# A change to a kernel

A Trainium2 kernel in raw Bass. Each change is traced through the code before it is run; then its result is given, and at the end why.

## The inputs

From the reference program:

~~~python
kernel_name = 'mk_decoder_postln_d2_seqx_r2_0e640f'
~~~

The reference program's inputs, by name, type and shape:

~~~text
x: float32 [8, 100, 512]
ctx_1024: float32 [8, 722, 512]
L0_attn_Wq: float32 [512, 512]
L0_attn_bq: float32 [512]
L0_attn_Wk: float32 [512, 512]
L0_attn_bk: float32 [512]
L0_attn_Wv: float32 [512, 512]
L0_attn_bv: float32 [512]
L0_attn_Wo: float32 [512, 512]
L0_attn_bo: float32 [512]
L0_xattn_WQ: float32 [512, 512]
L0_xattn_WK: float32 [512, 512]
L0_xattn_WV: float32 [512, 512]
L0_ffn_gate_w: float32 [512, 8]
L0_ffn_gate_b: float32 [8]
L0_ffn_w1: float32 [8, 512, 512]
L0_ffn_b1: float32 [8, 512]
L0_ffn_w2: float32 [8, 512, 512]
L0_ffn_b2: float32 [8, 512]
L0_ffn_w3: float32 [8, 512, 512]
L0_ffn_b3: float32 [8, 512]
L1_attn_Wq: float32 [512, 512]
L1_attn_Wk: float32 [512, 512]
L1_attn_Wv: float32 [512, 512]
L1_attn_Wo: float32 [512, 512]
L1_attn_W_down_kv: float32 [512, 128]
L1_attn_W_up_k: float32 [128, 512]
L1_attn_W_up_v: float32 [128, 512]
L1_xattn_Wq: float32 [1024, 512]
L1_xattn_bq: float32 [1024]
L1_xattn_Wk: float32 [1024, 512]
L1_xattn_bk: float32 [1024]
L1_xattn_Wv: float32 [1024, 512]
L1_xattn_bv: float32 [1024]
L1_xattn_Wo: float32 [512, 1024]
L1_xattn_bo: float32 [512]
L1_ffn_kernel: bfloat16 [512, 512]
L1_ffn_input_scale: float32 [1]
L1_ffn_kernel_scale: float32 [1]
L1_ffn_bias: bfloat16 [512]
~~~

## The kernel

This version passes the check below. Parts that the changes do not touch are left out, as marked.

~~~python
from contextlib import ExitStack
import numpy as np
import concourse.bass as bass
from concourse import mybir
ALU = mybir.AluOpType
ACT = mybir.ActivationFunctionType
AX = mybir.AxisListType
F32 = mybir.dt.float32
FR = mybir.dt.float32r
BF16 = mybir.dt.bfloat16
I32 = mybir.dt.int32
U32 = mybir.dt.uint32
P = 128
B, T, D = 8, 100, 512
S = 722
NH, HD = 16, 32
C = D // P
HPC = P // HD
N = B * T
HALF = N // 2
# ... lines 21 to 24 left out
E = 8
# ... lines 26 to 29 left out
XW = D + E
REGION = 896
MT = 20
SPARE = E * REGION
TOP = 229344
OWN = 8
ROWS = {"L0_attn_bq": 0, "L0_attn_bk": 1, "L0_attn_bv": 2, "L1_xattn_bq": 3, "L1_xattn_bk": 5,
        "L1_xattn_bv": 7, "L0_ffn_b1": 9, "L0_ffn_b2": 17, "L0_ffn_b3": 25}
NROWS = 33
# ... lines 39 to 61 left out
    earlier = (np.arange(T)[:, None] < np.arange(T)[None, :]).astype(f)
# ... lines 63 to 70 left out
        self.hi, self.lo = hi, lo
# ... lines 72 to 77 left out
        last = pe.matmul(out, a, b, start=(n == 0), stop=(n == len(products) - 1))
    return last
def program(nc, g, out):
    ctx = ExitStack()
    with ctx:
        def sb(name, shape, dt=F32, where=ctx):
            return where.enter_context(nc.sbuf_tensor(name, shape, dt))
        def pair(name, shape, where=ctx):
            return Pair(sb(name + "_hi", shape, FR, where), sb(name + "_lo", shape, FR, where))
# ... lines 87 to 89 left out
        def sem(name):
            held.append(nc.alloc_semaphore(name=name))
            return held[-1]
# ... lines 93 to 96 left out
        ps = ctx.enter_context(nc.psum_tensor("ps", [P, 8, 512], F32))
        ident = sb("ident", [P, P])
        identR = sb("identR", [P, P], FR)
        BT = sb("bias_turned", [P, C, NROWS])
# ... lines 101 to 155 left out
        def tile_job(products, dst, rows=P, cols=HALF, bias=None, scale=1.0):
            return (lambda pe, bank: emit_products(pe, bank, products),
                    lambda bank: bank[0:rows, 0:cols], dst, bias, scale)
        def flip_job(blocks, dst, rows=P, cols=512, bias=None):
# ... lines 160 to 165 left out
        def turn_weight(w, dst, nrow=C, ncol=C):
# ... lines 167 to 173 left out
        def project(wT, src, dst, bias=None, scale=1.0, kc=C, mc=C):
# ... lines 175 to 203 left out
        def fold_stage(name, chunks, a_rows, b_rows, dst, b_pair=None, extras=(), extra_jobs=()):
            where = ExitStack()
            RAW = 3
# ... lines 207 to 291 left out
            made, added, stat, aggr = (sem(f"{name}_{s}") for s in ("made", "added", "stat", "aggr"))
# ... lines 293 to 401 left out
        natural = lambda w, r=C: w.rearrange("(r p) i -> p r i", p=P)
# ... lines 403 to 411 left out
        ph = ExitStack()
# ... lines 413 to 422 left out
        nothing = sb("nothing", [P, XW], F32, wst)
# ... lines 424 to 428 left out
        for key, at in ROWS.items():
# ... lines 430 to 477 left out
        def value_jobs(srcT, w, dst, kc=C):
# ... lines 479 to 507 left out
        def attention_stage(name, q, k, v, yT, masked, decay, phase, rows_landed=None, plus=None, sync=None, share_at=None):
# ... lines 509 to 538 left out
            with nc.Block() as block:
# ... lines 540 to 559 left out
                    def turn(b, rs):
                        for r in rs:
                            key = ("w", b, r)
                            pe.wait_ge(ex, unit(b, r))
                            ring_free(pe, key)
                            for c in range(C):
                                mm = nc.tensor.transpose(bank(key)[0:T, c * T:(c + 1) * T],
                                                         E_[:, b % 2, r, c, :], ident[0:T, 0:T])
                            mm.then_inc(tp, 1)
# ... lines 569 to 667 left out
                def _(act):
# ... lines 669 to 680 left out
                    def keep(key):
                        kind, b, r = key
                        act.wait_ge(tp, at[key] + 1)
                        rows_ = T if kind == "w" else P
                        if kind == "w" and b >= 2 and r == 0:
                            act.wait_ge(summed, b - 1)
                        if kind == "s" and b >= 2:
                            act.wait_ge(yn, b - 1)
                        to = aT[:, b % 2, r, :, :] if kind == "w" else share[:, b % 2, :, :]
                        nc.scalar.activation(to, bank(key)[0:rows_, :].rearrange("p (c t) -> p c t", c=C),
                                             ACT.Identity).then_inc(kept, 1)
# ... lines 692 to 713 left out
        def rope_stage():
            made, biased, swapped, t1s, t2s, added = (sem("rope_" + s) for s in (
# ... lines 716 to 721 left out
            table = lambda t: t[:, :].unsqueeze(1).to_broadcast([P, HALF // T, T])
            by_batch = lambda a: a.rearrange("p (b t) -> p b t", t=T)
            with nc.Block() as block:
# ... lines 725 to 743 left out
                def _(act):
                    for n, (w, m, h, q) in enumerate(jobs):
# ... lines 746 to 748 left out
                        nc.scalar.activation(f[:, n % 4, :], ps[:, n % 4, 0:HALF], ACT.Identity,
                                             bias=brow("L0_attn_bq" if q else "L0_attn_bk")(m)).then_inc(biased, 1)
# ... lines 751 to 762 left out
                def _(dve):
                    nc.vector.tensor_copy(causal[:], causal_f.unsqueeze(1).to_broadcast([T, C, T])).then_inc(masked, 1)
                    for n, (w, m, h, q) in enumerate(jobs):
# ... lines 766 to 772 left out
                        to = (qf if q else kf)[:, m, h * HALF:(h + 1) * HALF]
# ... lines 774 to 777 left out
        RAWS = 5
# ... lines 779 to 781 left out
        ctx_landed = [[nc.alloc_semaphore(name=f"ctx{l}_landed{i}") for i in range(RAWS)] for l in range(2)]
        def load_context(sp, layer, b):
            whole = (KT - 1) * P
            landed = ctx_landed[layer][b % RAWS]
# ... lines 786 to 826 left out
        RING = 3
# ... lines 828 to 830 left out
        def context_rows(name, qT, aT_out, scale, phase):
# ... lines 832 to 836 left out
            landed = ctx_landed[0]
# ... lines 838 to 842 left out
            def tile_kept(eng, b, j):
# ... lines 844 to 847 left out
            with nc.Block() as block:
# ... lines 849 to 855 left out
                def _(pe):
                    def turn(b, js):
                        for j in js if b < B else ():
                            n = KT * b + j
                            if j == 0:
                                pe.wait_ge(landed[b % RAWS], 32 * (b // RAWS + 1))
                            if n >= RING:
                                tile_kept(pe, (n - RING) // KT, (n - RING) % KT)
                            for c in range(C):
                                mm = nc.tensor.transpose(ps[:, n % RING, c * P:c * P + keys(j)],
                                                         raw[b % RAWS][0:keys(j), j, c * P:(c + 1) * P],
                                                         ident[0:keys(j), 0:keys(j)])
                            mm.then_inc(turned, 1)
# ... lines 869 to 886 left out
                    def value(b, c):
# ... lines 888 to 891 left out
                        for j in range(KT):
                            mm = nc.tensor.matmul(ps[:, VB, c * T:(c + 1) * T],
                                                  raw[b % RAWS][0:keys(j), j, c * P:(c + 1) * P],
                                                  pT[0:keys(j), b % 2, j, :], start=j == 0, stop=j == KT - 1,
                                                  skip_group_check=True)
# ... lines 897 to 915 left out
                def _(act):
# ... lines 917 to 925 left out
                    def expo(b):
# ... lines 927 to 930 left out
                        nc.scalar.activation(pn[:, b % 2, :], scores_of(), ACT.Exp, bias=st[:, b % 2, 1:2], scale=scale,
                                             accum_out=st[:, b % 2, 2:3]).then_inc(ex, 1)
# ... lines 933 to 991 left out
        def context_columns(name, qT, aT_out, scale, phase, rowsum, qbk, rows_landed, beside):
# ... lines 993 to 998 left out
            landed = ctx_landed[1]
# ... lines 1000 to 1005 left out
            def tile_kept(eng, b, j):
# ... lines 1007 to 1009 left out
            with nc.Block() as block:
# ... lines 1011 to 1017 left out
                def _(pe):
                    def turn(b, js):
                        for j in js if b < B else ():
                            n = KT * b + j
                            if j == 0:
                                pe.wait_ge(landed[b % RAWS], 32 * (b // RAWS + 1))
                            if n >= RING:
                                tile_kept(pe, (n - RING) // KT, (n - RING) % KT)
                            for c in range(C):
                                mm = nc.tensor.transpose(ps[:, n % RING, c * P:c * P + keys(j)],
                                                         raw[b % RAWS][0:keys(j), j, c * P:(c + 1) * P],
                                                         ident[0:keys(j), 0:keys(j)])
                            mm.then_inc(turned, 1)
# ... lines 1031 to 1041 left out
                    def value(b, c):
# ... lines 1043 to 1046 left out
                        for j in range(KT):
                            mm = nc.tensor.matmul(ps[:, VB, c * T:(c + 1) * T],
                                                  raw[b % RAWS][0:keys(j), j, c * P:(c + 1) * P],
                                                  pT[0:keys(j), b % 2, j, :], start=j == 0, stop=j == KT - 1,
                                                  skip_group_check=True)
# ... lines 1052 to 1073 left out
                def _(act):
                    def keep(b, js):
                        for j in js if b < B else ():
                            if j in BY_DVE:
                                continue
                            act.wait_ge(turned, KT * b + j + 1)
                            if b >= 2 and j == 0:
                                act.wait_ge(scored, 2 * (b - 1))
                            nc.scalar.activation(ct[b % 2][:, :, j * P:j * P + keys(j)], tile_of(b, j),
                                                 ACT.Identity).then_inc(ct_act, 1)
                    def expo(b):
                        act.wait_ge(less, b + 1)
                        for j in range(KT):
                            ins = nc.scalar.activation(pk[:, b % 2, j, :], pk[:, b % 2, j, :], ACT.Exp,
                                                       bias=st[:, b % 2, 1, j:j + 1], scale=scale)
                        ins.then_inc(ex, 1)
                    def keep_a(b):
                        act.wait_ge(used, b + 1)
                        nc.scalar.activation(aT_out[:, :, b * T:(b + 1) * T],
                                             ps[:, VB, 0:C * T].rearrange("p (c t) -> p c t", c=C),
                                             ACT.Identity).then_inc(a_kept, 1)
# ... lines 1095 to 1107 left out
                def _(dve):
                    def keep(b, js):
                        for j in js if b < B else ():
                            if j not in BY_DVE:
                                continue
                            dve.wait_ge(turned, KT * b + j + 1)
                            if b >= 2 and j == BY_DVE[0]:
                                dve.wait_ge(scored, 2 * (b - 1))
                            nc.vector.tensor_copy(ct[b % 2][:, :, j * P:j * P + keys(j)], tile_of(b, j)
                                                  ).then_inc(ct_dve, 1)
                    def shift(b):
                        for i, rows_, j0, j1 in PARTS:
# ... lines 1120 to 1122 left out
                            nc.vector.tensor_tensor(
# ... lines 1124 to 1126 left out
                                ALU.add).then_inc(shifted, 1)
                        dve.wait_ge(shifted, 2 * (b + 1))
                        nc.vector.tensor_reduce(st[:, b % 2, 0, :], pk[:, b % 2], AX.X, ALU.max).then_inc(peak, 1)
                        dve.wait_ge(peak, b + 1)
                        nc.vector.tensor_scalar(st[:, b % 2, 1, :], st[:, b % 2, 0, :], -scale, None,
                                                ALU.mult).then_inc(less, 1)
                    def share(b):
# ... lines 1134 to 1136 left out
                        nc.vector.tensor_reduce(st[:, b % 2, 0, :], pk[:, b % 2], AX.X, ALU.add).then_inc(sums, 1)
# ... lines 1138 to 1140 left out
                        nc.vector.tensor_tensor(pT[:, b % 2], pk[:, b % 2],
                                                st[:, b % 2, 2, :].unsqueeze(2).to_broadcast([P, KT, T]),
                                                ALU.mult).then_inc(even, 1)
                    def count(b):
                        dve.wait_ge(summed, b + 1)
                        nc.vector.tensor_copy(rowsum[:, b:b + 1], ps[0:T, 5, 0:1]).then_inc(counted, 1)
# ... lines 1147 to 1174 left out
        rk, rv = (sb_at("l1_raw_" + n, [P, C, D], turned_at + 4 * C * D * i) for i, n in enumerate("kv"))
        rq_at = TOP - 4 * C * D
        rq = sb_at("l1_raw_q", [P, C, D], rq_at)
        rd, ru = (sb_at("l1_raw_" + n, [P, C, P], rq_at - 4 * C * P * (i + 1)) for i, n in enumerate(("down", "up_k")))
        rw = bo_rows[:].rearrange("p (c d) -> p c d", c=C)
# ... lines 1180 to 1182 left out
        chunked = lambda t: Pair(*(h[:, 0, :].rearrange("l (c d) -> l c d", c=C) for h in (t.hi, t.lo)))
        picks_at = rq_at - 4 * 2 * C * P - 4 * C * (HD + P)
        prep_at = picks_at - 4 * C * (D + 2 * LAT)
        sT = sb_at("l1_sT", [P, C, D], prep_at)
        wd = Pair(*(sb_at("l1_wd_" + half, [P, C, LAT], prep_at + 4 * C * (D + LAT * i), FR) for i, half in enumerate(("hi", "lo"))))
# ... lines 1188 to 1210 stand in the diff
        wq1 = sb_at("x1_wq", [P, HC, D], second_at)
        wk1 = (sb_at("x1_wk0", [P, C, D], second_at + 4 * HC * D), sb_at("x1_wk1", [P, C, D], xT_at + 4 * HC * D))
        woT = sb_at("x1_woT", [P, HC, D], turned_at)
        rows3 = sb_at("x1_rows", [3 * HD, D], shelf_at)
        in_wo1, in_wv1, in_wq1, in_wk1, in_decay, in_kv, in_qup = (nc.alloc_semaphore(name="x1_" + n) for n in (
            "in_wo", "in_wv", "in_wq", "in_wk", "in_decay", "in_kv", "in_qup"))
        PER = C * N // XW
        rows_own = sb_at("rows_own", [P, OWN, XW], shelf_at)
        def rows_of_tile(i):
            if i < OWN:
                return rows_own[:, i, :]
            half = xT.hi if i < OWN + PER else xT.lo
# ... lines 1223 to 1229 stand in the diff
        route = sb("route", [P, 4 * E * E + 2 * E + MT * (2 * E + 1)], F32, gt)
        early32, early = sb("earlier32", [T, T], F32, gt), sb("earlier", [T, T], BF16, gt)
        ones = sb("ones", [T, P], BF16, gt)
        lg = sb("logits", [E, B, T], F32, gt)
        gs = sb("gate_stat", [E, 3, B], F32, gt)
# ... lines 1235 to 1240 left out
        ind = sb("chosen", [T, B, E], F32, gt)
        indh = sb("chosen_half", [T, B, E], BF16, gt)
        spot = sb("spot", [T, B, E], F32, gt)
        spot2 = sb("spot2", [T, B, E], F32, gt)
        place = sb("place", [T, 2, B], F32, gt)
# ... lines 1246 to 1252 stand in the diff
                       ("expert", E), ("row", MT)):
            tables[key] = route[:, at0:at0 + n]
            at0 += n
        chain, mm_s, lg_s = sem("gate_chain"), sem("gate_mm"), sem("gate_act")
        routed = (nc.alloc_semaphore(name="in_route"), 32)
        assert nc.sbuf_base <= TOP - 4 * HC * D
        def fold_loads(sp):
            sp.dma_start(wo1[:], natural(g["L1_xattn_Wo"])).then_inc(in_wo1, 16)
# ... lines 1261 to 1264 left out
            for i in range(2):
                sp.dma_start(wk1[i][:], natural(g["L1_xattn_Wk"][i * C * P:(i + 1) * C * P, :])).then_inc(in_wk1, 16)
# ... lines 1267 to 1269 left out
        col = lambda key, k: BT[:, k % C, ROWS[key] + k // C:ROWS[key] + k // C + 1]
        folded, fold_kept = sem("folded"), sem("fold_kept")
        FOLD = ([("turn", c) for c in range(HC)] + [("n1", m) for m in range(C)] + [("rows", 0), ("m1", 0), ("cols", 0), ("bvo", 0)]
                + [("m1", m) for m in range(1, C)])
        fold_at = {u: n for n, u in enumerate(FOLD)}
# ... lines 1275 to 1281 stand in the diff
            @block.vector
            def _(dve):
                done = [0]
                def step(ins):
                    ins.then_inc(chain, 1)
                    done[0] += 1
                    dve.wait_ge(chain, done[0])
# ... lines 1289 to 1327 left out
                by = lambda t, n: t.rearrange("p (i e) -> p i e", e=n)
                dve.wait_ge(mm_s, 5)
                step(nc.vector.tensor_copy(count[:, 0, :], ps[:, 4, 0:E]))
                NS = REGION // P
                step(nc.vector.tensor_tensor(by(grid[:, 0:E * NS], NS),
# ... lines 1333 to 1351 stand in the diff
                step(nc.vector.tensor_reduce(tf[:, 2, :], tmp, AX.X, ALU.max))
                step(nc.vector.tensor_tensor(mine[:], across(tables["expert"], MT), down(tf[:, 2, :], MT), ALU.is_equal))
                step(nc.vector.scalar_tensor_tensor(tf[:, 3, :], tf[:, 2, :], float(REGION), tables["row"],
                                                    ALU.mult, ALU.add))
# ... lines 1356 to 1384 stand in the diff
                    mm = emit_products(nc.tensor, ps[0:E, h, 0:HALF],
                                       [(gw[:, k, :], xf[:, k, h * HALF:(h + 1) * HALF]) for k in range(C)])
                    mm.then_inc(mm_s, 1)
                def fold(*kinds):
                    for n in (fold_at[u] for u in kinds):
                        fold_one(n)
                def fold_one(n):
# ... lines 1392 to 1417 left out
                    elif kind == "cols":
                        pe.wait_ge(fold_kept, fold_at["rows", 0] + 1)
                        for i in range(2):
                            for c in range(C):
                                nc.tensor.matmul(bank[:, i * C + c:i * C + c + 1], rows3[:, c * P:(c + 1) * P],
                                                 ident[0:3 * HD, i * HD:i * HD + 1], start=True, stop=True,
                                                 skip_group_check=True)
# ... lines 1425 to 1454 left out
            def _(act):
                for h in range(2):
                    act.wait_ge(mm_s, h + 1)
                    nc.scalar.activation(lg[:, 4 * h:4 * h + 4, :].rearrange("e b t -> e (b t)"), ps[0:E, h, 0:HALF],
                                         ACT.Identity, bias=gb[:]).then_inc(lg_s, 1)
                act.wait_ge(chain, CH["sub"])
                nc.scalar.activation(lg[:], lg[:], ACT.Exp).then_inc(lg_s, 1)
                for n, (kind, m) in enumerate(FOLD):
                    act.wait_ge(folded, n + 1)
                    bank = fold_bank(n)
                    if kind == "rows":
                        to, src = rows3[:, :], bank[0:3 * HD, :]
                    elif kind == "cols":
                        nc.scalar.activation(aux[:], bank[:, 0:C], ACT.Identity)
                        nc.scalar.activation(uz[:], bank[:, C:2 * C], ACT.Identity)
                        to, src = bb[:], bank[:, 2 * C:2 * C + 1]
                    elif kind == "bvo":
                        to, src = bvo[:], bank
                    else:
                        to, src = {"turn": woT, "n1": n1, "m1": m1}[kind][:, m, :], bank
                    nc.scalar.activation(to, src, ACT.Identity).then_inc(fold_kept, 1)
# ... lines 1476 to 1484 stand in the diff
                    gather(sp, i)
            @block.gpsimd
            def _(pool):
                pool.wait_ge(cleared, 16)
                pool.wait_ge(chain, CH["placed"])
                for b in range(B):
                    for c in range(2):
                        nc.gpsimd.indirect_dma_start(
                            rows_dram, bass.IndirectOffsetOnAxis(places[:, c, b:b + 1], 0), xa[0:T, b, :], None
# ... lines 1494 to 1618 stand in the diff
                    elif 0 <= n - PREP_AT - 2 < len(PREP):
                        at = n - PREP_AT - 2
                        dve.wait_ge(prep_hi, at + 1)
# ... lines 1622 to 1634 stand in the diff
        in_picks, in_ro = nc.alloc_semaphore(name="in_picks"), (nc.alloc_semaphore(name="in_ro"), 16)
        def attention_loads(sp):
            sp.dma_start(picks[:], g["picks"]).then_inc(in_picks, 16)
            sp.dma_start(spreads[:], g["spreads"]).then_inc(in_picks, 16)
            sp.dma_start(ro[:], natural(g["L1_attn_Wo"])).then_inc(in_ro[0], 16)
# ... lines 1640 to 1646 stand in the diff
        ph.close()
        free_semaphores()
        PIECE = C * D // B
        k_tmp = [sb(f"k_quant{i}", [P, PIECE], F32, late) for i in range(2)]
# ... lines 1651 to 1654 left out
        ph = ExitStack()
# ... lines 1656 to 1670 left out
        def late_loads(sp):
            context_ahead(1, 2)(sp)
            sp.dma_start(bo_rows[:], g["L1_xattn_bo"].partition_broadcast(P)).then_inc(in_bo1, 16)
            sp.dma_start(kq[:].rearrange("p (c d) -> p c d", c=C), natural(g["L1_ffn_kernel"])).then_inc(in_f8[0], 16)
# ... lines 1675 to 1686 left out
        halves, ones = sem("m1_halves"), sem("ones1")
        def split_high(act):
            nc.scalar.activation(m1p.hi[:, :, :], m1[:], ACT.Identity).then_inc(halves, 1)
            nc.scalar.activation(uzp.hi[:, :, :], whole_u, ACT.Identity).then_inc(halves, 1)
        def split_low(dve):
            dve.wait_ge(halves, 1)
            nc.vector.tensor_tensor(m1p.lo[:, :, :], m1[:], m1p.hi[:, :, :].bitcast(F32), ALU.subtract).then_inc(halves, 1)
            dve.wait_ge(halves, 3)
            nc.vector.tensor_tensor(uzp.lo[:, :, :], whole_u, uzp.hi[:, :, :].bitcast(F32), ALU.subtract).then_inc(halves, 1)
# ... lines 1696 to 1698 left out
            nc.vector.tensor_tensor(sc_in[:, 2:3], sc_in[:, 0:1], sc_k[:, 0:1], ALU.mult).then_inc(ones, 1)
# ... lines 1700 to 1703 left out
        ph = ExitStack()
# ... lines 1705 to 1712 left out
        k_step = sem("kernel_step")
# ... lines 1714 to 1740 left out
        rounded, scaled_in, step_s, tps, cps, mms, evs, bss, wide, ident_s = (sem("f8_" + s) for s in (
# ... lines 1742 to 1746 left out
        with nc.Block() as block:
            @block.scalar
            def _(act):
                def scale_in(b):
                    nc.scalar.activation(x16[:, b, :], x[0:T, b, :], ACT.Identity).then_inc(rounded, 1)
# ... lines 1752 to 1756 left out
                for b in range(B):
                    act.wait_ge(tps, b + 1)
                    bank = ps[:, b % 2, :].bitcast(BF16)
                    nc.scalar.activation(xqT[:, :, b * T:(b + 1) * T],
                                         bank[:, 0:C * T].rearrange("p (c t) -> p c t", c=C),
                                         ACT.Identity).then_inc(cps, 1)
# ... lines 1763 to 1768 left out
            def _(dve):
                def finish(b):
                    dve.wait_ge(evs, b + 1)
                    nc.vector.tensor_tensor(y16[:, b, :], y16[:, b, :], bias16[0:T, :], ALU.add).then_inc(bss, 1)
# ... lines 1773 to 1849 left out
~~~

## The check

Each version is built for the chip and then run in the instruction-level simulator with its race detector on. The run must end, and the outputs must be finite and agree with the reference within bounds. A version can fail by a data race, a semaphore race, a deadlock, NaN or inf, wrong values, a read of memory that it has not written, or a refusal by the build. The simulator fills memory that was never written with NaN and refuses most reads of bytes that still belong to an earlier tile.

## Change 1, to the kernel above

~~~diff
--- before.py
+++ after.py
@@ -1188,23 +1188,23 @@
         ro = sb_at("l1_ro", [P, C, D], rq_at)
         ph = ExitStack()
         indT = sb("indT", [E, N], FR, ph)
-        Vn = pair("v_natural", [E, D], ph)
+        chosen_tile = sb("chosen_tile", [MT, N], FR, ph)
+        Vn = pair("v_natural", [MT, D], ph)
         ff = ExitStack()
         NL = 3
         w_at = nc.sbuf_base
-        w = sb("ffn_w", [P, 2, NL, C, D], F32, ff)
-        bias = sb("ffn_bias", [P, 2, NL, D], F32, ff)
+        SLOTS = 6
+        w = sb("ffn_w", [P, SLOTS, C, D], F32, ff)
         expert_w = [g[f"L0_ffn_w{i}"].rearrange("e (c p) o -> p e c o", p=P) for i in (1, 2, 3)]
-        expert_b = [g[f"L0_ffn_b{i}"] for i in (1, 2, 3)]
-        w_landed = [sem(f"ffn_landed{l}") for l in range(NL)]
-        WHOLE = 2 * 16
-        def load_layer(r, l, expert):
-            if r:
-                nc.sync.wait_ge(w_landed[l], WHOLE * r)
-            nc.sync.dma_start(w[:, r % 2, l, :, :], expert_w[l][:, bass.ds(expert, 1)].rearrange("p a c o -> p (a c) o")
-                              ).then_inc(w_landed[l], 16)
-            nc.sync.dma_start(bias[:, r % 2, l, :], expert_b[l][bass.ds(expert, 1), :].to_broadcast([P, D])
-                              ).then_inc(w_landed[l], 16)
+        units = [(t - l, l) for t in range(MT + NL - 1) for l in range(NL) if 0 <= t - l < MT]
+        unit_at = {u: n for n, u in enumerate(units)}
+        w_landed = [sem(f"ffn_landed{s}") for s in range(SLOTS)]
+        def expert_of(sp, i):
+            return sp.value_load(table[0:1, 0, i:i + 1], min_val=0, max_val=E - 1)
+        def load_unit(sp, n, expert):
+            i, l = units[n]
+            sp.dma_start(w[:, n % SLOTS, :, :], expert_w[l][:, bass.ds(expert, 1)].rearrange("p a c o -> p (a c) o")
+                         ).then_inc(w_landed[n % SLOTS], 16)
         second_at = w_at + 4 * NL * C * D
         wo1 = sb_at("x1_wo", [P, C, 2 * D], xT_at)
         wv1 = sb_at("x1_wv", [P, HC, D], TOP - 4 * HC * D)
@@ -1223,7 +1223,9 @@
             at = (i - OWN) % PER * XW
             return half[:, :, :].rearrange("p c n -> p (c n)")[:, at:at + XW].bitcast(F32)
         places = sb("places", [T, 2, B], U32, ff)
-        table = sb("tile_table", [P, 5, MT], I32, ff)
+        table = sb("tile_table", [P, 2, MT], I32, ff)
+        bsel = sb("tile_bias", [P, C, MT, NL], F32, ff)
+        mineT = sb("tile_expert_turned", [E, MT], FR, ff)
         mine = sb("tile_expert", [P, MT, E], F32, ff)
         scattered = sem("rows_scattered")
         gt = ExitStack()
@@ -1246,7 +1248,9 @@
         count = sb("count", [P, 5, E], F32, gt)
         grid = sb("grid", [P, MT * E], F32, gt)
         grid2 = sb("grid2", [P, MT * E], F32, gt)
-        tf = sb("tile_f", [P, 6, MT], F32, gt)
+        tf = sb("tile_f", [P, 4, MT], F32, gt)
+        picked = sb("picked_bias", [P, MT, NL, E], F32, gt)
+        turning = sb("turning", [E, MT, E], F32, gt)
         tables = {}
         at0 = 0
         for key, n in (("base", E), ("steps", E * (REGION // P)), ("before", E * E), ("tile", MT * E),
@@ -1275,7 +1279,7 @@
         fold_bank = lambda n: ps[:, (7, 0, 1)[n % 3], :]
         gathered = [sem(f"rows_gathered{i}") for i in range(MT)]
         def gather(sp, i):
-            row = sp.value_load(table[0:1, 2, i:i + 1], min_val=0, max_val=SPARE)
+            row = sp.value_load(table[0:1, 1, i:i + 1], min_val=0, max_val=SPARE)
             sp.dma_start(rows_of_tile(i), rows_dram[bass.ds(row, P), :]).then_inc(gathered[i], 16)
         with nc.Block() as block:
             CH = {}
@@ -1333,19 +1337,16 @@
                                              count[:, 0, :].unsqueeze(2).to_broadcast([P, E, NS]),
                                              by(tables["steps"], NS), ALU.is_gt))
                 step(nc.vector.tensor_reduce(count[:, 1, :], by(grid[:, 0:E * NS], NS), AX.X, ALU.add))
-                tiles_of, begin, full, rank = (count[:, n, :] for n in range(1, 5))
+                tiles_of, begin, full = (count[:, n, :] for n in range(1, 4))
                 square = by(grid[:, 0:E * E], E)
                 across = lambda t, n=E: t.unsqueeze(1).to_broadcast([P, n, E])
                 down = lambda t, n: t.unsqueeze(2).to_broadcast([P, n, E])
                 step(nc.vector.tensor_scalar(full, tiles_of, 1.0, None, ALU.min))
                 step(nc.vector.tensor_tensor(square, by(tables["before"], E), across(tiles_of), ALU.mult))
                 step(nc.vector.tensor_reduce(begin, square, AX.X, ALU.add))
-                step(nc.vector.tensor_tensor(square, by(tables["before"], E), across(full), ALU.mult))
-                step(nc.vector.tensor_reduce(rank, square, AX.X, ALU.add))
                 opened, tmp = by(grid[:, :], E), by(grid2[:, :], E)
                 step(nc.vector.tensor_tensor(opened, across(begin, MT), by(tables["tile"], E), ALU.is_le))
                 step(nc.vector.tensor_tensor(opened, opened, across(full, MT), ALU.mult))
-                step(nc.vector.tensor_reduce(tf[:, 0, :], opened, AX.X, ALU.add))
                 step(nc.vector.tensor_tensor(tmp, opened, across(begin, MT), ALU.mult))
                 step(nc.vector.tensor_reduce(tf[:, 1, :], tmp, AX.X, ALU.max))
                 step(nc.vector.tensor_tensor(tmp, opened, across(tables["expert"], MT), ALU.mult))
@@ -1356,29 +1357,21 @@
                 step(nc.vector.scalar_tensor_tensor(tf[:, 3, :], tf[:, 1, :], float(-P), tf[:, 3, :],
                                                     ALU.mult, ALU.add))
                 step(nc.vector.tensor_scalar(tf[:, 3, :], tf[:, 3, :], float(SPARE), None, ALU.min))
-                same = by(grid2[:, 0:E * E], E)
-                step(nc.vector.tensor_tensor(same, across(rank), down(tables["expert"], E), ALU.is_equal))
-                step(nc.vector.tensor_tensor(same, same, across(full), ALU.mult))
-                step(nc.vector.tensor_tensor(square, same, across(tables["expert"]), ALU.mult))
-                step(nc.vector.tensor_reduce(tf[:, 4, 0:E], square, AX.X, ALU.add))
-                step(nc.vector.tensor_tensor(same, across(rank), down(tables["expert"], E), ALU.is_le))
-                step(nc.vector.tensor_tensor(same, same, across(tiles_of), ALU.mult))
-                step(nc.vector.tensor_reduce(tf[:, 5, 0:E], same, AX.X, ALU.add))
-                step(nc.vector.tensor_tensor(full, tables["expert"],
-                                             tf[:, 0, MT - 1:MT].to_broadcast([P, E]), ALU.subtract))
-                step(nc.vector.tensor_scalar(full, full, -1.0, float(MT), ALU.is_ge, ALU.mult))
-                step(nc.vector.tensor_tensor(tf[:, 5, 0:E], tf[:, 5, 0:E], full, ALU.add))
-                step(nc.vector.tensor_scalar(tf[:, 5, 0:E], tf[:, 5, 0:E], float(MT), None, ALU.min))
-                nc.vector.tensor_scalar(table[:, 0, :], tf[:, 0, :], float(WHOLE), None, ALU.mult)
-                nc.vector.tensor_copy(table[:, 2:3, :], tf[:, 3:4, :])
-                nc.vector.tensor_copy(table[:, 3:5, 0:E], tf[:, 4:6, 0:E])
-                step(nc.vector.tensor_scalar(tf[:, 1, :], tf[:, 0, :], 1.0, None, ALU.subtract))
-                step(nc.vector.tensor_copy(table[:, 1:2, :], tf[:, 1:2, :]))
-                step(nc.vector.tensor_scalar(table[:, 1, :], table[:, 1, :], 1, None, ALU.bitwise_and))
+                nc.vector.tensor_copy(table[:, 0:1, :], tf[:, 2:3, :])
+                step(nc.vector.tensor_copy(table[:, 1:2, :], tf[:, 3:4, :]))
                 CH["table"] = done[0]
                 dve.wait_ge(mm_s, 6)
                 for h in range(2):
                     step(nc.vector.tensor_copy(indT[:, h * HALF:(h + 1) * HALF], ps[0:E, 5 + h, 0:HALF]))
+                first_bias = ROWS["L0_ffn_b1"]
+                for c in range(C):
+                    of_expert = BT[:, c, first_bias:first_bias + NL * E].rearrange("p (l e) -> p l e", e=E)
+                    step(nc.vector.tensor_tensor(picked[:], mine[:].unsqueeze(2).to_broadcast([P, MT, NL, E]),
+                                                 of_expert.unsqueeze(1).to_broadcast([P, MT, NL, E]), ALU.mult))
+                    step(nc.vector.tensor_reduce(bsel[:, c], picked[:], AX.X, ALU.add))
+                step(nc.vector.tensor_tensor(turning[:], mine[0:E], ident[0:E, 0:E].unsqueeze(1).to_broadcast([E, MT, E]),
+                                             ALU.mult))
+                step(nc.vector.tensor_reduce(mineT[:], turning[:], AX.X, ALU.max))
             @block.tensor
             def _(pe):
                 for h in range(2):
@@ -1476,9 +1469,8 @@
             @block.sync
             def _(sp):
                 sp.wait_ge(chain, CH["table"])
-                expert = sp.value_load(table[0:1, 3, 0:1], min_val=0, max_val=E - 1)
-                for l in range(NL):
-                    load_layer(0, l, expert)
+                for n in range(NL):
+                    load_unit(sp, n, expert_of(sp, units[n][0]))
                 sp.wait_ge(scattered, 16 * 2 * B)
                 sp.wait_ge(folded, fold_at["bvo", 0] + 1)
                 for i in range(OWN):
@@ -1494,125 +1486,170 @@
                         ).then_inc(scattered, 16)
         gt.close()
         RING = 3
-        h_rows = sb("ffn_h", [P, NL - 1, D], F32, ff)
-        hT = sb("ffn_hT", [P, RING, C, P], F32, ff)
-        y = sb("ffn_y", [P, 2, D], F32, ff)
-        gates = sb("ffn_gates", [P, MT, E], F32, ff)
-        made = [sem(f"ffn_made{l}") for l in range(NL)]
-        added = [sem(f"ffn_added{l}") for l in range(NL)]
-        turned, kept, gated, rect, used, v_hi, v_lo = (sem("ffn_" + s) for s in (
-            "turned", "kept", "gated", "relu", "used", "v_hi", "v_lo"))
-        units = [(t - l, l) for t in range(MT + NL - 1) for l in range(NL) if 0 <= t - l < MT]
-        LAG = 2
-        unit_at = {u: n for n, u in enumerate(units)}
+        xh, h1, h2 = (sb("ffn_" + n, [P, 2, C, P], F32, ff) for n in ("xh", "h1", "h2"))
+        into = (xh, h1, h2)
+        y = sb("ffn_y", [P, 2, C, P], F32, ff)
+        gates, gate = sb("ffn_gates", [P, 2, E], F32, ff), sb("ffn_gate", [P, 2, 1], F32, ff)
+        gate_row = sb("ffn_gate_row", [P, 2, P], F32, ff)
+        vT = sb("ffn_vT", [P, C, MT], F32, ff)
+        turned, kept, made, h1_kept, h2_kept, gated, gate_col, gate_rows, rows_kept, weighed, counted, v_flip, v_hi, v_lo, by_tile, tile_kept = (
+            sem("ffn_" + s) for s in ("turned", "kept", "made", "h1_kept", "h2_kept", "gated", "gate_col", "gate_rows",
+                                      "rows_kept", "weighed", "counted", "v_flip", "v_hi", "v_lo", "by_tile", "tile_kept"))
         summed, prep_hi, prep_lo = sem("kv_sum"), sem("prep_hi"), sem("prep_lo")
         PREP = [(chunked(pu), ru[:]), (chunked(pw), rw)] + [(pq[:, 2 * i:2 * i + 2, :], rq[:, 2 * i:2 * i + 2, :]) for i in range(2)]
         PREP_AT = unit_at[14, 0]
+        acc = lambda n: ps[:, n % RING, :].rearrange("p (m t) -> p m t", m=C)
+        grow = lambda i: ps[:, 6 + i % 2, 0:P]
+        def unit_made(eng, i, l, quarter=C - 1):
+            eng.wait_ge(made, C * unit_at[i, l] + quarter + 1)
+        def unit_taken(eng, n):
+            i, l = units[n]
+            eng.wait_ge((h1_kept, h2_kept, weighed)[l], C * (i + 1))
         with nc.Block() as block:
             @block.sync
             def _(sp):
-                for r in range(1, E):
-                    expert = sp.value_load(table[0:1, 3, r:r + 1], min_val=0, max_val=E - 1)
-                    if r >= 2:
-                        through = sp.value_load(table[0:1, 4, r - 2:r - 1], min_val=1, max_val=MT)
-                    for l in range(NL):
-                        if r >= 2:
-                            sp.wait_ge(added[l], through)
-                        load_layer(r, l, expert)
-                    if r == 1:
-                        for i in range(OWN, MT):
-                            gather(sp, i)
-                        for to, key in ((rk, "Wk"), (rv, "Wv")):
-                            sp.dma_start(to[:], natural(g["L1_attn_" + key])).then_inc(in_kv, 16)
-                        sp.dma_start(rd[:], g["L1_attn_W_down_kv"].rearrange("(c p) l -> p c l", p=P)).then_inc(in_qup, 16)
-                        sp.dma_start(ru[:], g["L1_attn_W_up_k"].rearrange("l (c d) -> l c d", c=C)).then_inc(in_qup, 16)
-                        sp.dma_start(rw[:], g["L1_attn_W_up_v"].rearrange("l (c d) -> l c d", c=C)).then_inc(in_qup, 16)
-                        sp.dma_start(rq[:], natural(g["L1_attn_Wq"])).then_inc(in_qup, 16)
-                for l in range(NL):
-                    sp.wait_ge(w_landed[l], WHOLE * E)
+                last = [(rk, natural(g["L1_attn_Wk"]), in_kv), (rv, natural(g["L1_attn_Wv"]), in_kv),
+                        (rd, g["L1_attn_W_down_kv"].rearrange("(c p) l -> p c l", p=P), in_qup),
+                        (ru, g["L1_attn_W_up_k"].rearrange("l (c d) -> l c d", c=C), in_qup),
+                        (rw, g["L1_attn_W_up_v"].rearrange("l (c d) -> l c d", c=C), in_qup),
+                        (rq, natural(g["L1_attn_Wq"]), in_qup)]
+                more = OWN
+                for n in range(NL, len(units)):
+                    expert = expert_of(sp, units[n][0])
+                    if n >= SLOTS:
+                        sp.wait_ge(made, C * (n - SLOTS + 1))
+                    load_unit(sp, n, expert)
+                    if n >= SLOTS - 1 and more < MT:
+                        gather(sp, more)
+                        more += 1
+                    elif more == MT and last:
+                        to, src, landed = last.pop(0)
+                        sp.dma_start(to if to is rw else to[:], src).then_inc(landed, 16)
+                for s in range(SLOTS):
+                    sp.wait_ge(w_landed[s], 16 * (len(units) // SLOTS))
             @block.tensor
             def _(pe):
-                parity, need = {}, {}
-                def turn(n):
-                    i, l = units[n]
-                    if l == 0:
-                        pe.wait_ge(gathered[i], 16)
-                        src = rows_of_tile(i)
+                def turn(i):
+                    pe.wait_ge(gathered[i], 16)
+                    if i >= 2:
+                        pe.wait_ge(kept, i - 1)
+                    for c in range(C):
+                        mm = nc.tensor.transpose(ps[:, 3 + i % 2, c * P:(c + 1) * P], rows_of_tile(i)[:, c * P:(c + 1) * P],
+                                                 ident[:, :])
+                    mm.then_inc(turned, 1)
+                def spread_gate(i):
+                    pe.wait_ge(gate_col, i + 1)
+                    if i >= 2:
+                        pe.wait_ge(rows_kept, i - 1)
                     else:
-                        pe.wait_ge(added[l - 1], i + 1)
-                        src = h_rows[:, l - 1, :]
-                    if n >= 2:
-                        pe.wait_ge(kept, n - 1)
-                    for c in range(C):
-                        mm = nc.tensor.transpose(ps[:, 3 + n % 2, c * P:(c + 1) * P], src[:, c * P:(c + 1) * P], ident[:, :])
-                    mm.then_inc(turned, 1)
+                        pe.wait_ge(tile_kept, 2)
+                    nc.tensor.matmul(grow(i), gate[:, i % 2, :].to_broadcast([P, P]), ident[:, :],
+                                     start=True, stop=True).then_inc(gate_rows, 1)
                 def layer(n):
                     i, l = units[n]
+                    pe.wait_ge(w_landed[n % SLOTS], 16 * (n // SLOTS + 1))
+                    if n >= RING:
+                        unit_taken(pe, n - RING)
                     if l == 0:
-                        parity[i] = pe.value_load(table[0:1, 1, i:i + 1], min_val=0, max_val=1)
-                        need[i] = pe.value_load(table[0:1, 0, i:i + 1], min_val=WHOLE, max_val=WHOLE * E)
-                    pe.wait_ge(w_landed[l], need[i])
-                    pe.wait_ge(kept, n + 1)
-                    if n >= RING:
-                        before, lb = units[n - RING]
-                        pe.wait_ge(added[lb], before + 1)
-                    for k in range(C):
-                        mm = nc.tensor.matmul(ps[:, n % RING, :], hT[:, n % RING, k, :],
-                                              w[:, bass.ds(parity[i], 1), l, k, :].rearrange("p a o -> p (a o)"),
-                                              start=k == 0, stop=k == C - 1)
-                    mm.then_inc(made[l], 1)
-                def total(i):
-                    pe.wait_ge(rect, i + 1)
-                    pe.wait_ge(gated, i + 1)
-                    nc.tensor.matmul(ps[0:E, 5, :], gates[:, i, :], y[:, i % 2, :], start=i == 0, stop=i == MT - 1
-                                     ).then_inc(used, 1)
+                        pe.wait_ge(kept, i + 1)
+                    for m in range(C):
+                        for k in range(C):
+                            if l and m == 0:
+                                pe.wait_ge((h1_kept, h2_kept)[l - 1], C * i + k + 1)
+                            mm = nc.tensor.matmul(acc(n)[:, m, :], w[:, n % SLOTS, k, m * P:(m + 1) * P],
+                                                  into[l][:, i % 2, k, :], start=k == 0, stop=k == C - 1,
+                                                  skip_group_check=True)
+                        mm.then_inc(made, 1)
                 turn(0)
-                for n in range(len(units) + LAG):
-                    if n + 1 < len(units):
-                        turn(n + 1)
-                    if n < len(units):
-                        layer(n)
-                    if n >= LAG and units[n - LAG][1] == NL - 1:
-                        total(units[n - LAG][0])
+                for n, (i, l) in enumerate(units):
+                    if n + 1 < len(units) and units[n + 1][1] == 0:
+                        turn(units[n + 1][0])
+                    if l == 1:
+                        spread_gate(i)
+                    layer(n)
+                    if n == 2:
+                        for h in range(2):
+                            nc.tensor.matmul(ps[0:MT, 5 + h, 0:HALF], mineT[:, :], indT[:, h * HALF:(h + 1) * HALF],
+                                             start=True, stop=True).then_inc(by_tile, 1)
+                pe.wait_ge(counted, C * MT)
+                for c in range(C):
+                    mm = nc.tensor.transpose(ps[0:MT, 5, c * P:(c + 1) * P], vT[:, c, :], ident[:, :])
+                mm.then_inc(v_flip, 1)
             @block.scalar
             def _(act):
-                def keep(n):
-                    i, l = units[n]
-                    act.wait_ge(turned, n + 1)
-                    if n >= RING:
-                        before, lb = units[n - RING]
-                        act.wait_ge(made[lb], before + 1)
-                    nc.scalar.activation(hT[:, n % RING, :, :], ps[:, 3 + n % 2, :].rearrange("p (c t) -> p c t", c=C),
-                                         ACT.Relu if l else ACT.Identity).then_inc(kept, 1)
-                def rectify(i):
-                    act.wait_ge(added[NL - 1], i + 1)
-                    nc.scalar.activation(y[:, i % 2, :], y[:, i % 2, :], ACT.Relu).then_inc(rect, 1)
-                for n in range(len(units) + LAG):
+                def keep(i):
+                    act.wait_ge(turned, i + 1)
+                    if i >= 2:
+                        unit_made(act, i - 2, 0)
+                    nc.scalar.activation(xh[:, i % 2, :, :], ps[:, 3 + i % 2, :].rearrange("p (c t) -> p c t", c=C),
+                                         ACT.Identity).then_inc(kept, 1)
+                def first_layer(n, i):
+                    for m in range(C):
+                        act.wait_ge(made, C * n + m + 1)
+                        if m == 0 and i >= 2:
+                            unit_made(act, i - 2, 1)
+                        nc.scalar.activation(h1[:, i % 2, m, :], acc(n)[:, m, :], ACT.Relu,
+                                             bias=bsel[:, m, i, 0:1]).then_inc(h1_kept, 1)
+                def total(i):
+                    for m in range(C):
+                        act.wait_ge(weighed, C * i + m + 1)
+                        nc.scalar.activation(y[:, i % 2, m, :], y[:, i % 2, m, :], ACT.Relu,
+                                             accum_out=vT[:, m, i:i + 1]).then_inc(counted, 1)
+                keep(0)
+                for n, (i, l) in enumerate(units):
+                    if n + 1 < len(units) and units[n + 1][1] == 0:
+                        keep(units[n + 1][0])
                     if 0 <= n - PREP_AT - 1 < len(PREP):
                         if n == PREP_AT + 1:
                             act.wait_ge(in_qup, 16 * 4)
                             act.wait_ge(summed, 1)
                         to, src = PREP[n - PREP_AT - 1]
                         nc.scalar.activation(to.hi, src, ACT.Identity).then_inc(prep_hi, 1)
-                    if n < len(units):
-                        keep(n)
-                    if n >= LAG and units[n - LAG][1] == NL - 1:
-                        rectify(units[n - LAG][0])
-                act.wait_ge(used, MT)
-                nc.scalar.activation(Vn.hi[:, :], ps[0:E, 5, :], ACT.Identity).then_inc(v_hi, 1)
+                    if l == 0:
+                        first_layer(n, i)
+                    elif l == 1:
+                        act.wait_ge(gate_rows, i + 1)
+                        if i >= 2:
+                            act.wait_ge(weighed, C * (i - 1))
+                        nc.scalar.activation(gate_row[:, i % 2, :], grow(i), ACT.Identity).then_inc(rows_kept, 1)
+                    elif l == NL - 1:
+                        total(i)
+                    if n == 2:
+                        for h in range(2):
+                            act.wait_ge(by_tile, h + 1)
+                            nc.scalar.activation(chosen_tile[:, h * HALF:(h + 1) * HALF], ps[0:MT, 5 + h, 0:HALF],
+                                                 ACT.Identity).then_inc(tile_kept, 1)
+                act.wait_ge(v_flip, 1)
+                nc.scalar.activation(Vn.hi[:, :], ps[0:MT, 5, :], ACT.Identity).then_inc(v_hi, 1)
             @block.vector
             def _(dve):
-                parity = {}
+                def second_layer(n, i):
+                    for m in range(C):
+                        dve.wait_ge(made, C * n + m + 1)
+                        if m == 0 and i >= 2:
+                            unit_made(dve, i - 2, NL - 1)
+                        nc.vector.tensor_scalar(h2[:, i % 2, m, :], acc(n)[:, m, :], bsel[:, m, i, 1:2], 0.0,
+                                                ALU.add, ALU.max).then_inc(h2_kept, 1)
+                def gate_of(i):
+                    dve.wait_ge(gated, i + 1)
+                    if i >= 2:
+                        dve.wait_ge(gate_rows, i - 1)
+                    nc.vector.tensor_reduce(gate[:, i % 2, :], gates[:, i % 2, :], AX.X, ALU.add).then_inc(gate_col, 1)
+                def weigh(n, i):
+                    dve.wait_ge(rows_kept, i + 1)
+                    if i >= 2:
+                        dve.wait_ge(counted, C * (i - 1))
+                    for m in range(C):
+                        dve.wait_ge(made, C * n + m + 1)
+                        nc.vector.scalar_tensor_tensor(y[:, i % 2, m, :], acc(n)[:, m, :], bsel[:, m, i, 2:3], gate_row[:, i % 2, :],
+                                                       ALU.add, ALU.mult).then_inc(weighed, 1)
                 for n, (i, l) in enumerate(units):
                     if l == 0:
-                        parity[i] = dve.value_load(table[0:1, 1, i:i + 1], min_val=0, max_val=1)
-                    dve.wait_ge(made[l], i + 1)
-                    if l == NL - 1 and i >= 2:
-                        dve.wait_ge(used, i - 1)
-                    dst = y[:, i % 2, :] if l == NL - 1 else h_rows[:, l, :]
-                    nc.vector.tensor_tensor(dst, ps[:, n % RING, :],
-                                            bias[:, bass.ds(parity[i], 1), l, :].rearrange("p a o -> p (a o)"),
-                                            ALU.add).then_inc(added[l], 1)
+                        gate_of(i)
+                    elif l == 1:
+                        second_layer(n, i)
+                    elif l == NL - 1:
+                        weigh(n, i)
                     if n == PREP_AT:
                         dve.wait_ge(in_kv, 32)
                         nc.vector.tensor_tensor(rk[:], rk[:], rv[:], ALU.add).then_inc(summed, 1)
@@ -1622,13 +1659,15 @@
                         to, src = PREP[at]
                         nc.vector.tensor_tensor(to.lo, src, to.hi.bitcast(F32), ALU.subtract).then_inc(prep_lo, 1)
                 dve.wait_ge(v_hi, 1)
-                nc.vector.tensor_tensor(Vn.lo[:, :], ps[0:E, 5, :], Vn.hi[:, :].bitcast(F32), ALU.subtract
+                nc.vector.tensor_tensor(Vn.lo[:, :], ps[0:MT, 5, :], Vn.hi[:, :].bitcast(F32), ALU.subtract
                                         ).then_inc(v_lo, 1)
             @block.gpsimd
             def _(pool):
                 for i in range(MT):
                     pool.wait_ge(gathered[i], 16)
-                    nc.gpsimd.tensor_tensor(gates[:, i, :], rows_of_tile(i)[:, D:XW], mine[:, i, :],
+                    if i >= 2:
+                        pool.wait_ge(gate_col, i - 1)
+                    nc.gpsimd.tensor_tensor(gates[:, i % 2, :], rows_of_tile(i)[:, D:XW], mine[:, i, :],
                                             ALU.mult).then_inc(gated, 1)
         ff.close()
         picks, spreads = sb_at("picks1", [P, C, HD], picks_at), sb_at("spreads1", [P, C, P], picks_at + 4 * C * HD)
@@ -1640,7 +1679,7 @@
             sp.wait_ge(in_picks, 32)
             sp.wait_ge(in_decay, 16)
         norm_stage("norm2", lambda pe, bank, b: emit_products(pe, bank, [
-            (indT[:, b * T:(b + 1) * T], Vn.hi[:, :]), (indT[:, b * T:(b + 1) * T], Vn.lo[:, :])]), x,
+            (chosen_tile[:, b * T:(b + 1) * T], Vn.hi[:, :]), (chosen_tile[:, b * T:(b + 1) * T], Vn.lo[:, :])]), x,
             sync=attention_loads, side=turn_weight(rk, sT) + [
                 tile_job([(sT[:, k, m * P:(m + 1) * P], rd[:, k, :]) for k in range(C)], wd[:, m, :], cols=LAT)
                 for m in range(C)])
~~~

### Trace

1. The diff, in order.
   - Hunk 1 adds `chosen_tile` [20, 800] FR, makes `Vn` [20, 512], turns `w` into 6 slots, drops the broadcast `bias`, and adds `units`, `w_landed[6]`, `expert_of` and `load_unit`.
   - Hunks 2 and 3 cut `table` to 2 rows and add `bsel`, `mineT`, `picked` and `turning`, with `tf` at 4 rows.
   - Hunk 4 makes `gather` read table row 1.
   - Hunk 5 drops the rank arithmetic and adds the bias choice and the `mineT` steps on `chain`.
   - Hunk 6 preloads units 0 to 2.
   - Hunk 7 rewrites the expert block: banks 0-2 for `acc`, 3 and 4 for turns, 5 and 6 for by-tile, 6 and 7 for `grow`, with many new semaphores.
   - Hunk 8 has norm2 use `chosen_tile`.

2. Unit order. `for t in range(MT + NL - 1) for l in range(NL) if 0 <= t - l < MT` gives n=0 (0,0), n=1 (1,0), n=2 (0,1), n=3 (2,0), n=4 (1,1), n=5 (0,2), n=6 (3,0). It ends with 57 (19,1), 58 (18,2), 59 (19,2). That is 60 units, 10 per slot, so the final wait of 16*10 = 160 per slot matches.

3. Weight slots. Could a load overwrite a slot in use? Load n=6 waits `made >= C*(n - SLOTS + 1)` = 4, which is unit 0 finished. Load n=59 waits for 216, which is unit 53 finished. `layer(n)` waits `16 * (n // SLOTS + 1)`, and only one load per slot is in flight at a time, since the next one follows the matmuls that waited on the former. The full 16 means that the data landed, as the Trainium skill's DMA page states. Closed. The aliases at `second_at` take HC*D + C*D words. The fold that uses them lies in the earlier block, before slots 3 to 5 are loaded.

4. Table. Row 0 is `tf[:, 2]`, the expert, and row 1 is `tf[:, 3]`, the row. The first copy has no increment of its own; the second copy follows it on the same strict FIFO engine, and SP waits for `CH["table"]`. Both sources were completed by earlier `step` waits. Values stay in 0..7 and 0..SPARE.

5. Bias and `mineT`. `of_expert` takes rows 9 to 32 of the 33 in `BT`; the loading lines are left out, but `ROWS` names b1 at 9, b2 at 17 and b3 at 25. `picked` has three free dims [20, 3, 8], and its reduce gives [20, 3] into `bsel[:, c]`. `turning[e', t, e]` keeps only e = e', and its max gives `mineT[e', t]`. Every pair is separated by `step`. These shapes agree.

6. Arithmetic. `y = (acc + bias) * gate` followed by Relu equals gate * Relu for the nonnegative gates expected here. The row sum per tile goes to `vT`, and `chosen_tile` spreads it back over tokens by expert. The result is the same sum split by tile.

7. Space. Per partition, removed: bias 12288, `h_rows` 4096, `hT` 6144, old gates 640. Added: `chosen_tile` 3200, `xh`/`h1`/`h2` 12288, `bsel` 960, `gate_row` 1024, `vT` 320 and small tiles. The peak in this block shrinks, so no sum is needed.

8. PE loop of the new block, first trips.
   - Before the loop, `turn(0)` waits `gathered[0]`.
   - n=0: the next unit is (1,0), so `turn(1)`, then `layer(0)`: w_landed[0] >= 16, kept >= 1, `made` reaches 4.
   - n=1: the next unit (0,1) is not layer 0, so only `layer(1)`: kept >= 2, `made` reaches 8.
   - n=2: the unit is (0,1) and the next is (2,0), so `turn(2)` waits kept >= 1. Then `if l == 1: spread_gate(i)` runs with i=0.

9. `spread_gate(0)`. It first does `pe.wait_ge(gate_col, i + 1)` = 1. Pool multiplies the gates after `gathered[0]` and increments `gated`; DVE `gate_of(0)` at n=0 then increments `gate_col`. That wait is met. Then `if i >= 2` is false, and the kept context line `else:` leads to `pe.wait_ge(tile_kept, 2)`.

10. Who raises `tile_kept` to 2? Only ACT, in its `if n == 2:` part: `act.wait_ge(by_tile, h + 1)` and then the copy with `.then_inc(tile_kept, 1)`. Who raises `by_tile`? Only PE, in `if n == 2:` after `layer(n)`: `nc.tensor.matmul(ps[0:MT, 5 + h, 0:HALF], ...).then_inc(by_tile, 1)`. On the PE queue the order is `turn(2)`, `spread_gate(0)`, `layer(2)`, then the by-tile matmuls. The wait for `tile_kept` 2 therefore stands ahead of the matmuls that it needs.

11. Could PE pass the wait? The Trainium skill's TensorE page says that matmuls start and complete in program order, and that only weight loads are pulled ahead. An explicit wait in the PE stream holds what follows it. `tile_kept` is a new semaphore from `sem(...)` with no other increment in the printed lines, and in this diff the name occurs only in this block. The cycle stands: PE waits on `tile_kept`, ACT's increment waits on `by_tile`, and that waits on PE.

12. ACT independently. At n=2, l is 1, so ACT first does `act.wait_ge(gate_rows, i + 1)` = 1. That increment comes from the very matmul in `spread_gate(0)` behind the blocked wait. So ACT never reaches its n==2 part either. There is a second cycle: ACT needs `gate_rows`, PE needs `tile_kept`, and `tile_kept` comes later on ACT.

13. The other engines. DVE at n=2 enters `second_layer(2, 0)` and waits `made >= 9`, but `made` stays at 8. SP at n=8 waits `made >= 12` and stops. Pool at i=2 needs `gate_col >= 1` and proceeds; at i=3 it needs 2, met by DVE's n=1 `gate_of(1)`; at i=4 it needs 3 and stops. Nothing releases PE.

14. Remaining places, briefly. `acc` banks are released by `unit_taken` at C*(i+1) of the right consumer. Turn banks 3 and 4 are released by `kept`. Bank 6, shared by by-tile h=1 and `grow(0)`, is what the `tile_kept` wait protects; it guards the right bank but is placed before its producer. `vT` is flipped only after `counted` 80. None of these fails before the stall.

15. Weighing. The stall at n=2 involves no timing or data dependence and occurs on every schedule. No race or unwritten read was found ahead of it, and the operand shapes look legal. The forecast is that PE, ACT, DVE, SP and Pool stop for ever in the expert block, with PE at the wait for `tile_kept` 2.

Verdict before the run: it deadlocks (chance of passing: 2 in 100).

### Result

The version failed with a data race.

~~~text
PsumBankConflict: PSUM bank conflict (core 0): Activation READ(ps) and the earlier PE WRITE(ps) both use PSUM bank 0, partitions 0-31, and nothing orders them: the earlier instruction is PE instruction #1935 and engine Activation is only synchronized with PE instructions through #1925.
Prior Instruction I-5397 :  PE Matmult out=[dt.float32@ps_set+384:[[4096, 128], [1, 128]]] in=[dt.float32@ffn_xh_set+128:[[1024, 128], [1, 128]], dt.float32@ffn_w_set+896:[[12288, 128], [1, 128]]] start_tensor_calc=False stop_tensor_calc=False tile_size=(128, 128) tile_position=(0, 0) 
Current Instruction I-6821 : ACT Activation wait:S[ffn_made]>=1 out=[dt.float32@ffn_h1_set:[[1024, 128], [1, 128]]] in=[dt.float32@ps_set:[[4096, 128], [1, 128]], dt.float32@tile_bias_set:[[240, 128], [1, 1]], 1, 0] func=ActivationFunctionType.Relu  update:S[ffn_h1_kept]++1
~~~

## Trying a fix

Activation reads bank 0 at `made` 1 while PE #1935 writes there; only #1925 is ordered before it. `made` rises per quarter, and all four quarters of `acc(0)` share bank 0. PE's `+384` is quarter m=3, weight offset 896 is k=1, ten matmuls after the end of m=0. The wait `C * n + m + 1` set it off. The same line in `second_layer` and `weigh` conflicts with PE likewise. Here each is made to wait for the whole unit, `C * (n + 1)`; a bank of its own for each quarter of the three `acc` units would need more PSUM. Steps 10 and 12 also hold: PE waits for `tile_kept` 2 before issuing the by-tile matmuls, and Activation waits for `gate_rows` before its copies. Both by-tile parts must precede `spread_gate(0)`; moving them to n=1 keeps bank 6 guarded.

~~~diff
--- before.py
+++ after.py
@@ -1568,5 +1568,5 @@
                         spread_gate(i)
                     layer(n)
-                    if n == 2:
+                    if n == 1:
                         for h in range(2):
                             nc.tensor.matmul(ps[0:MT, 5 + h, 0:HALF], mineT[:, :], indT[:, h * HALF:(h + 1) * HALF],
@@ -1586,5 +1586,5 @@
                 def first_layer(n, i):
                     for m in range(C):
-                        act.wait_ge(made, C * n + m + 1)
+                        act.wait_ge(made, C * (n + 1))
                         if m == 0 and i >= 2:
                             unit_made(act, i - 2, 1)
@@ -1615,5 +1615,5 @@
                     elif l == NL - 1:
                         total(i)
-                    if n == 2:
+                    if n == 1:
                         for h in range(2):
                             act.wait_ge(by_tile, h + 1)
@@ -1626,5 +1626,5 @@
                 def second_layer(n, i):
                     for m in range(C):
-                        dve.wait_ge(made, C * n + m + 1)
+                        dve.wait_ge(made, C * (n + 1))
                         if m == 0 and i >= 2:
                             unit_made(dve, i - 2, NL - 1)
@@ -1641,5 +1641,5 @@
                         dve.wait_ge(counted, C * (i - 1))
                     for m in range(C):
-                        dve.wait_ge(made, C * n + m + 1)
+                        dve.wait_ge(made, C * (n + 1))
                         nc.vector.scalar_tensor_tensor(y[:, i % 2, m, :], acc(n)[:, m, :], bsel[:, m, i, 2:3], gate_row[:, i % 2, :],
                                                        ALU.add, ALU.mult).then_inc(weighed, 1)
~~~

All three readers now start after the last matmul into their bank, and `unit_taken` holds back the next write there. At n=1 Activation needs only `made` 8 and `by_tile` 2, both raised before PE reaches `spread_gate(0)`, so both cycles open. A unit with l above 0 depends on a unit at least two places earlier, so the later waits close no new cycle. Space and final counts stay the same. The remaining risk is a fault in left-out aliases or in numbers that the early stop hid. Chance of passing: 85 in 100.

The patched version passed the check.

The pass confirms that whole-unit waits plus the by-tile parts at n=1 suffice in the simulator; the patched version was not run on a chip. It cures both faults and keeps the change, giving up only reads of early quarters while PE finishes a unit. No run tested the by-tile move alone. "Both by-tile parts must precede `spread_gate(0)`" is too strong: by-tile h=1 in bank 7, guarded before `grow(1)`, would also break the cycles.

## Why change 1 failed

The rule that decides the first fault is in the Trainium skill's PSUM page: two engines must not access one bank × quadrant together, whichever columns they touch. Before the change, `mm.then_inc(made[l], 1)` stood after the whole k loop, so each DVE read followed the unit's last write to its bank.

The second rule is that a wait in an engine's stream must not stand ahead of the instruction that leads to its release.

A chip is harmed by the first fault too: that page reports `PSUM_COLLISION`, status 1004 and mostly wrong read data when the accesses overlap, disjoint columns included (not run for this kernel).

The trace in hindsight. Step 14 is where the forecast went wrong. It checked only when `acc` banks are released "by `unit_taken` at C*(i+1) of the right consumer" and ended "None of these fails before the stall". Step 15 then found no race.

It was assumed that a finished quarter may be read while its bank is still being filled. Step 8 had even noted `made` reaching 4 for one unit. The first read is released after 4 of that unit's 16 matmuls, at n=0, before the stall at n=2.

The cycles in steps 9 to 12 are real by the printed lines, though no run showed them. The patched version lacks them, because both `if n == 2:` parts became `if n == 1:`.

Step 1 also miscounts the hunks. The rank arithmetic is dropped in the fifth and sixth, the bias choice and `mineT` are added in the sixth, the preload is the seventh, the rewritten block the eighth and ninth, and norm2 the tenth.

To carry over. When a change signals a PSUM result in parts so that another engine can start sooner, check whether PE can write the same bank × quadrant after the signal without first waiting for the read; disjoint columns do not separate the accesses. Do this from the first unit before ranking a later stall as the first failure.
